# Layer 1 attention: relative-position bias and value band limited to the query rows within reach, with the distance matmuls split by row half

A Trainium2 kernel in raw Bass, reviewed for correctness before it was run.

## The reference

~~~python
import numpy as np
import jax
import jax.numpy as jnp
def _softmax(x, axis=-1):
    return jax.nn.softmax(x, axis=axis)
def _gelu(x):
    return jax.nn.gelu(x, approximate=True)
def _silu(x):
    return jax.nn.silu(x)
def _sigmoid(x):
    return jax.nn.sigmoid(x)
def _layernorm(x, axis=-1, eps=1e-05):
    m = jnp.mean(x, axis=axis, keepdims=True)
    v = jnp.var(x, axis=axis, keepdims=True)
    return (x - m) / jnp.sqrt(v + eps)
def _scatter_add(tgt, idx, src, axis=0):
    return tgt.at[idx].add(src)
def _segment_sum(src, seg, n):
    return jax.ops.segment_sum(src, seg, n)
kernel_name = 'mk_xattn_ffn_d2_seqx_r4_0e161b'
def setup_inputs(seed: int=0):
    np.random.seed(seed)
    _w = jnp.asarray
    def _rec_inputs():
        import jax
        import jax.numpy as jnp
        _rk = jax.random.key(seed)
        x = 7.22e-05 + 1 * jax.random.normal(jax.random.fold_in(_rk, 1), (16, 128, 256), jnp.float32)
        _lenS = 128 - jax.random.randint(jax.random.fold_in(_rk, 7), (16,), 0, max(1, 128 // 4) + 1, jnp.int32)
        _lenS2 = 128 - jax.random.randint(jax.random.fold_in(_rk, 8), (16,), 0, max(1, 128 // 4) + 1, jnp.int32)
        _ctx_1024P = jax.random.normal(jax.random.fold_in(_rk, 11), (16, 16, 256), jnp.float32)
        _ctx_1024c = jax.random.dirichlet(jax.random.fold_in(_rk, 511), 0.3 * jnp.ones((16,), jnp.float32), (16, 128))
        _ctx_1024t = jnp.einsum('bsk,bkd->bsd', _ctx_1024c, _ctx_1024P)
        _ctx_1024t = _ctx_1024t * jax.lax.rsqrt(jnp.mean(jnp.square(_ctx_1024t)) + 1e-12) * 0.953939
        ctx_1024 = 4.13588e-05 + 0.999923 * (_ctx_1024t + 0.3 * jax.random.normal(jax.random.fold_in(_rk, 611), (16, 128, 256), jnp.float32))
        _validS = jnp.arange(128)[None, :] < _lenS[:, None]
        _validS2 = jnp.arange(128)[None, :] < _lenS2[:, None]
        _causal = jnp.tril(jnp.ones((128, 128), dtype=bool))
        mask_Bx1x1xS2_ik0 = jnp.where(jnp.broadcast_to(_validS2[:, None, None, :], (16, 1, 1, 128)), 0, 1).astype(jnp.int32)
        return (x, ctx_1024, mask_Bx1x1xS2_ik0)
    x, ctx_1024, mask_Bx1x1xS2_ik0 = _rec_inputs()
    def _L0_xattn_setup():
        import jax, jax.numpy as jnp
        import numpy as np
        D_MODEL = 256
        N_HEAD = 16
        D_HEAD = D_MODEL // N_HEAD
        SCALE = D_HEAD ** 0.5
        LN_EPS = 1e-06
        def _split_heads(x):
            b, s, _ = x.shape
            return x.reshape(b, s, N_HEAD, D_HEAD).transpose(0, 2, 1, 3)
        key = jax.random.key(seed)
        ks = jax.random.split(key, 8)
        B, S = (4, 512)
        w_std = (2.0 / (D_MODEL + D_MODEL)) ** 0.5 / 2 ** 0.5
        return {'query': jax.random.normal(ks[0], (B, S, D_MODEL), jnp.float32), 'key': jax.random.normal(ks[1], (B, S, D_MODEL), jnp.float32), 'value': jax.random.normal(ks[2], (B, S, D_MODEL), jnp.float32), 'attn_mask': jax.random.randint(ks[3], (B, 1, 1, S), 0, 2, jnp.int32), 'Wq': jax.random.normal(ks[4], (D_MODEL, D_MODEL), jnp.float32) * w_std, 'bq': jnp.zeros((D_MODEL,), jnp.float32), 'Wk': jax.random.normal(ks[5], (D_MODEL, D_MODEL), jnp.float32) * w_std, 'bk': jnp.zeros((D_MODEL,), jnp.float32), 'Wv': jax.random.normal(ks[6], (D_MODEL, D_MODEL), jnp.float32) * w_std, 'bv': jnp.zeros((D_MODEL,), jnp.float32), 'gamma': jnp.ones((D_MODEL,), jnp.float32), 'beta': jnp.zeros((D_MODEL,), jnp.float32)}
    _L0_xattn_all = _L0_xattn_setup()
    _L0_xattn_in = {k: v for k, v in _L0_xattn_all.items() if k in ('Wq', 'bq', 'Wk', 'bk', 'Wv', 'bv', 'gamma', 'beta')}
    del _L0_xattn_all
    def _L0_ffn_setup():
        import jax, jax.numpy as jnp
        import numpy as np
        D, H, N, K = (256, 512, 8, 2)
        B, S = (4, 512)
        key = jax.random.key(seed)
        ks = jax.random.split(key, 4)
        x = jax.random.normal(ks[0], (B, S, D), dtype=jnp.float32)
        Wr = jax.random.normal(ks[1], (N, D), dtype=jnp.float32) / np.sqrt(D)
        br = jnp.zeros((N,), jnp.float32)
        Wl1 = jax.random.normal(ks[2], (N, D, 2 * H), dtype=jnp.float32) / np.sqrt(D)
        bl1 = jnp.zeros((N, 2 * H), jnp.float32)
        Wl2 = jax.random.normal(ks[3], (N, H, D), dtype=jnp.float32) / np.sqrt(H)
        bl2 = jnp.zeros((N, D), jnp.float32)
        biases_N = jnp.zeros((N,), jnp.float32)
        return {'x': x, 'Wr': Wr, 'br': br, 'Wl1': Wl1, 'bl1': bl1, 'Wl2': Wl2, 'bl2': bl2, 'biases_N': biases_N}
    _L0_ffn_all = _L0_ffn_setup()
    _L0_ffn_in = {k: v for k, v in _L0_ffn_all.items() if k in ('Wr', 'br', 'Wl1', 'bl1', 'Wl2', 'bl2', 'biases_N')}
    del _L0_ffn_all
    def _L1_xattn_setup():
        import jax, jax.numpy as jnp
        import numpy as np
        H = 16
        D = 64
        SCALE = D ** (-0.5)
        TEXT = 77
        IMG = 16
        AUD = 32
        MAXREL = 16
        B, NQ, QD = (32, 256, 256)
        INNER = H * D
        def _heads(t):
            return t.reshape(t.shape[0], t.shape[1], H, D)
        key = jax.random.key(seed)
        ks = jax.random.split(key, 14)
        w = lambda k, s: jax.random.normal(k, s, jnp.float32) * 0.02
        return {'x': jax.random.normal(ks[0], (B, NQ, QD), jnp.float32), 'context': jax.random.normal(ks[1], (B, TEXT + IMG + AUD, QD), jnp.float32), 'Wq': w(ks[2], (QD, INNER)), 'Wk': w(ks[3], (QD, INNER)), 'Wv': w(ks[4], (QD, INNER)), 'Wk_ip': w(ks[5], (QD, INNER)), 'Wv_ip': w(ks[6], (QD, INNER)), 'Wk_ap': w(ks[7], (QD, INNER)), 'Wv_ap': w(ks[8], (QD, INNER)), 'Wo': w(ks[9], (INNER, QD)), 'bo': jnp.zeros((QD,), jnp.float32), 'rel_k': w(ks[10], (2 * MAXREL + 1, D)), 'rel_v': w(ks[11], (2 * MAXREL + 1, D)), 'alpha': jnp.zeros((), jnp.float32), 'beta': jnp.zeros((), jnp.float32)}
    _L1_xattn_all = _L1_xattn_setup()
    _L1_xattn_in = {k: v for k, v in _L1_xattn_all.items() if k in ('Wq', 'Wk', 'Wv', 'Wk_ip', 'Wv_ip', 'Wk_ap', 'Wv_ap', 'Wo', 'bo', 'rel_k', 'rel_v', 'alpha', 'beta')}
    del _L1_xattn_all
    def _L1_ffn_setup():
        import jax, jax.numpy as jnp
        import numpy as np
        B, S, D_MODEL, D_HIDDEN = (4, 512, 256, 1024)
        def act_quant(x):
            scale = 127.0 / jnp.clip(jnp.max(jnp.abs(x), axis=-1, keepdims=True), 1e-05)
            return jnp.clip(jnp.round(x * scale), -128, 127) / scale
        def weight_quant(w):
            scale = 1.0 / jnp.clip(jnp.mean(jnp.abs(w)), 1e-05)
            return jnp.clip(jnp.round(w * scale), -1, 1) / scale
        def bit_linear(x, w):
            xq = x + jax.lax.stop_gradient(act_quant(x) - x)
            wq = w + jax.lax.stop_gradient(weight_quant(w) - w)
            return jnp.einsum('bsd,hd->bsh', xq, wq)
        def depthwise_conv1d(x_bcl, w, b):
            y = jax.lax.conv_general_dilated(x_bcl, w, window_strides=(1,), padding=[(1, 1)], dimension_numbers=('NCH', 'OIH', 'NCH'), feature_group_count=x_bcl.shape[1])
            return y + b[None, :, None]
        key = jax.random.key(seed)
        ks = jax.random.split(key, 5)
        lim1 = 1.0 / np.sqrt(D_MODEL)
        lim2 = 1.0 / np.sqrt(D_HIDDEN)
        limc = 1.0 / np.sqrt(3.0)
        return {'x': jax.random.normal(ks[0], (B, S, D_MODEL), dtype=jnp.float32), 'w1': jax.random.uniform(ks[1], (D_HIDDEN, D_MODEL), jnp.float32, -lim1, lim1), 'conv_w': jax.random.uniform(ks[2], (D_HIDDEN, 1, 3), jnp.float32, -limc, limc), 'conv_b': jax.random.uniform(ks[3], (D_HIDDEN,), jnp.float32, -limc, limc), 'w2': jax.random.uniform(ks[4], (D_MODEL, D_HIDDEN), jnp.float32, -lim2, lim2)}
    _L1_ffn_all = _L1_ffn_setup()
    _L1_ffn_in = {k: v for k, v in _L1_ffn_all.items() if k in ('w1', 'conv_w', 'conv_b', 'w2')}
    del _L1_ffn_all
    return {'x': x, 'ctx_1024': ctx_1024, 'mask_Bx1x1xS2_ik0': mask_Bx1x1xS2_ik0, 'L0_xattn_Wq': _L0_xattn_in['Wq'], 'L0_xattn_bq': _L0_xattn_in['bq'], 'L0_xattn_Wk': _L0_xattn_in['Wk'], 'L0_xattn_bk': _L0_xattn_in['bk'], 'L0_xattn_Wv': _L0_xattn_in['Wv'], 'L0_xattn_bv': _L0_xattn_in['bv'], 'L0_xattn_gamma': _L0_xattn_in['gamma'], 'L0_xattn_beta': _L0_xattn_in['beta'], 'L0_ffn_Wr': _L0_ffn_in['Wr'], 'L0_ffn_br': _L0_ffn_in['br'], 'L0_ffn_Wl1': _L0_ffn_in['Wl1'], 'L0_ffn_bl1': _L0_ffn_in['bl1'], 'L0_ffn_Wl2': _L0_ffn_in['Wl2'], 'L0_ffn_bl2': _L0_ffn_in['bl2'], 'L0_ffn_biases_N': _L0_ffn_in['biases_N'], 'L1_xattn_Wq': _L1_xattn_in['Wq'], 'L1_xattn_Wk': _L1_xattn_in['Wk'], 'L1_xattn_Wv': _L1_xattn_in['Wv'], 'L1_xattn_Wk_ip': _L1_xattn_in['Wk_ip'], 'L1_xattn_Wv_ip': _L1_xattn_in['Wv_ip'], 'L1_xattn_Wk_ap': _L1_xattn_in['Wk_ap'], 'L1_xattn_Wv_ap': _L1_xattn_in['Wv_ap'], 'L1_xattn_Wo': _L1_xattn_in['Wo'], 'L1_xattn_bo': _L1_xattn_in['bo'], 'L1_xattn_rel_k': _L1_xattn_in['rel_k'], 'L1_xattn_rel_v': _L1_xattn_in['rel_v'], 'L1_xattn_alpha': _L1_xattn_in['alpha'], 'L1_xattn_beta': _L1_xattn_in['beta'], 'L1_ffn_w1': _L1_ffn_in['w1'], 'L1_ffn_conv_w': _L1_ffn_in['conv_w'], 'L1_ffn_conv_b': _L1_ffn_in['conv_b'], 'L1_ffn_w2': _L1_ffn_in['w2']}
def reference(x, ctx_1024, mask_Bx1x1xS2_ik0, L0_xattn_Wq, L0_xattn_bq, L0_xattn_Wk, L0_xattn_bk, L0_xattn_Wv, L0_xattn_bv, L0_xattn_gamma, L0_xattn_beta, L0_ffn_Wr, L0_ffn_br, L0_ffn_Wl1, L0_ffn_bl1, L0_ffn_Wl2, L0_ffn_bl2, L0_ffn_biases_N, L1_xattn_Wq, L1_xattn_Wk, L1_xattn_Wv, L1_xattn_Wk_ip, L1_xattn_Wv_ip, L1_xattn_Wk_ap, L1_xattn_Wv_ap, L1_xattn_Wo, L1_xattn_bo, L1_xattn_rel_k, L1_xattn_rel_v, L1_xattn_alpha, L1_xattn_beta, L1_ffn_w1, L1_ffn_conv_w, L1_ffn_conv_b, L1_ffn_w2):
    import jax
    import jax.numpy as jnp
    def _L0_xattn_ref(query, key, value, attn_mask, Wq, bq, Wk, bk, Wv, bv, gamma, beta):
        import jax, jax.numpy as jnp
        import numpy as np
        D_MODEL = 256
        N_HEAD = 16
        D_HEAD = D_MODEL // N_HEAD
        SCALE = D_HEAD ** 0.5
        LN_EPS = 1e-06
        def _split_heads(x):
            b, s, _ = x.shape
            return x.reshape(b, s, N_HEAD, D_HEAD).transpose(0, 2, 1, 3)
        q = _split_heads(query @ Wq.T + bq)
        k = _split_heads(key @ Wk.T + bk)
        v = _split_heads(value @ Wv.T + bv)
        scores = jnp.einsum('bhqd,bhkd->bhqk', q, k) / SCALE
        scores = jnp.where(attn_mask == 0, jnp.float32(-1000000000.0), scores)
        w = jax.nn.softmax(scores, axis=-1)
        att = jnp.einsum('bhqk,bhkd->bhqd', w, v)
        b, h, s, d = att.shape
        att = att.transpose(0, 2, 1, 3).reshape(b, s, D_MODEL)
        x = att + key
        mu = jnp.mean(x, axis=-1, keepdims=True)
        var = jnp.mean(jnp.square(x - mu), axis=-1, keepdims=True)
        return (x - mu) / jnp.sqrt(var + LN_EPS) * gamma + beta
    def _L0_ffn_ref(x, Wr, br, Wl1, bl1, Wl2, bl2, biases_N):
        import jax, jax.numpy as jnp
        import numpy as np
        D, H, N, K = (256, 512, 8, 2)
        B, S = (4, 512)
        Bb, Ss, Dd = x.shape
        scores_BSN = jnp.einsum('bsd,nd->bsn', x, Wr) + br
        w_BSN = jax.nn.softmax(scores_BSN, axis=-1)
        _, idx_BSK = jax.lax.top_k(scores_BSN + biases_N[None, None, :], K)
        val_BSK = jnp.take_along_axis(w_BSN, idx_BSK, axis=-1)
        val_BSK = val_BSK / jnp.sum(val_BSK, axis=-1, keepdims=True)
        M = Bb * Ss
        x_MD = x.reshape(M, Dd)
        idx_MK = idx_BSK.reshape(M, K)
        val_MK = val_BSK.reshape(M, K)
        h_NM2H = jnp.einsum('md,ndh->nmh', x_MD, Wl1) + bl1[:, None, :]
        a_NMH, b_NMH = (h_NM2H[..., :H], h_NM2H[..., H:])
        y_NMD = jnp.einsum('nmh,nhd->nmd', jax.nn.silu(a_NMH) * b_NMH, Wl2) + bl2[:, None, :]
        ew_MN = jnp.zeros((M, N), x.dtype)
        ew_MN = ew_MN.at[jnp.arange(M)[:, None], idx_MK].set(val_MK)
        y_MD = jnp.einsum('mn,nmd->md', ew_MN, y_NMD)
        return y_MD.reshape(Bb, Ss, Dd)
    def _L1_xattn_ref(x, context, Wq, Wk, Wv, Wk_ip, Wv_ip, Wk_ap, Wv_ap, Wo, bo, rel_k, rel_v, alpha, beta):
        import jax, jax.numpy as jnp
        import numpy as np
        H = 16
        D = 64
        SCALE = D ** (-0.5)
        TEXT = 77
        IMG = 16
        AUD = 32
        MAXREL = 16
        B, NQ, QD = (32, 256, 256)
        INNER = H * D
        def _heads(t):
            return t.reshape(t.shape[0], t.shape[1], H, D)
        b, nq, _ = x.shape
        q = _heads(x @ Wq)
        ctx_t = context[:, :TEXT]
        ctx_i = context[:, TEXT:TEXT + IMG]
        ctx_a = context[:, TEXT + IMG:]
        k = _heads(ctx_t @ Wk)
        v = _heads(ctx_t @ Wv)
        sim = jnp.einsum('bihd,bjhd->bhij', q, k) * SCALE
        dist = jnp.clip(jnp.arange(TEXT)[None, :] - jnp.arange(nq)[:, None], -MAXREL, MAXREL) + MAXREL
        k2 = rel_k[dist]
        sim = sim + jnp.einsum('bihd,ijd->bhij', q, k2) * SCALE
        attn = jax.nn.softmax(sim, axis=-1)
        out = jnp.einsum('bhij,bjhd->bihd', attn, v)
        out = out + jnp.einsum('bhij,ijd->bihd', attn, rel_v[dist])
        def stream(W_k, W_v, ctx):
            kh = _heads(ctx @ W_k)
            vh = _heads(ctx @ W_v)
            a = jax.nn.softmax(jnp.einsum('bihd,bjhd->bhij', q, kh) * SCALE, axis=-1)
            return jnp.einsum('bhij,bjhd->bihd', a, vh)
        out = out + stream(Wk_ip, Wv_ip, ctx_i) * (jnp.tanh(alpha) + 1.0)
        out = out + stream(Wk_ap, Wv_ap, ctx_a) * (jnp.tanh(beta) + 1.0)
        out = out.reshape(b, nq, INNER)
        return out @ Wo + bo
    def _L1_ffn_ref(x, w1, conv_w, conv_b, w2):
        import jax, jax.numpy as jnp
        import numpy as np
        B, S, D_MODEL, D_HIDDEN = (4, 512, 256, 1024)
        def act_quant(x):
            scale = 127.0 / jnp.clip(jnp.max(jnp.abs(x), axis=-1, keepdims=True), 1e-05)
            return jnp.clip(jnp.round(x * scale), -128, 127) / scale
        def weight_quant(w):
            scale = 1.0 / jnp.clip(jnp.mean(jnp.abs(w)), 1e-05)
            return jnp.clip(jnp.round(w * scale), -1, 1) / scale
        def bit_linear(x, w):
            xq = x + jax.lax.stop_gradient(act_quant(x) - x)
            wq = w + jax.lax.stop_gradient(weight_quant(w) - w)
            return jnp.einsum('bsd,hd->bsh', xq, wq)
        def depthwise_conv1d(x_bcl, w, b):
            y = jax.lax.conv_general_dilated(x_bcl, w, window_strides=(1,), padding=[(1, 1)], dimension_numbers=('NCH', 'OIH', 'NCH'), feature_group_count=x_bcl.shape[1])
            return y + b[None, :, None]
        h = bit_linear(x, w1)
        h = depthwise_conv1d(h.transpose(0, 2, 1), conv_w, conv_b)
        h = h.transpose(0, 2, 1)
        h = jax.nn.silu(h)
        return bit_linear(h, w2)
    x = x + _L0_xattn_ref(_layernorm(x, axis=-1), ctx_1024, ctx_1024, mask_Bx1x1xS2_ik0, L0_xattn_Wq, L0_xattn_bq, L0_xattn_Wk, L0_xattn_bk, L0_xattn_Wv, L0_xattn_bv, L0_xattn_gamma, L0_xattn_beta)
    x = x + _L0_ffn_ref(_layernorm(x, axis=-1), L0_ffn_Wr, L0_ffn_br, L0_ffn_Wl1, L0_ffn_bl1, L0_ffn_Wl2, L0_ffn_bl2, L0_ffn_biases_N)
    x = x + _L1_xattn_ref(_layernorm(x, axis=-1), ctx_1024, L1_xattn_Wq, L1_xattn_Wk, L1_xattn_Wv, L1_xattn_Wk_ip, L1_xattn_Wv_ip, L1_xattn_Wk_ap, L1_xattn_Wv_ap, L1_xattn_Wo, L1_xattn_bo, L1_xattn_rel_k, L1_xattn_rel_v, L1_xattn_alpha, L1_xattn_beta)
    x = x + _L1_ffn_ref(_layernorm(x, axis=-1), L1_ffn_w1, L1_ffn_conv_w, L1_ffn_conv_b, L1_ffn_w2)
    return x
_drawn_inputs = setup_inputs
def setup_inputs(seed=0):
    import zlib
    import numpy as np
    out = dict(_drawn_inputs(seed))
    spreads = {'L0_xattn_bq': (0.0, 0.33),
     'L0_xattn_bk': (0.0, 2.0),
     'L0_xattn_bv': (0.0, 0.1),
     'L0_xattn_gamma': (1.0, 0.2),
     'L0_xattn_beta': (0.0, 0.1),
     'L0_ffn_br': (0.0, 0.1),
     'L0_ffn_bl1': (0.0, 0.1),
     'L0_ffn_bl2': (0.0, 0.1),
     'L0_ffn_biases_N': (0.0, 0.1),
     'L1_xattn_bo': (0.0, 0.1)}
    factors = {'L1_xattn_Wq': 8.0,
     'L1_xattn_Wk': 8.0,
     'L1_xattn_Wk_ip': 8.0,
     'L1_xattn_Wk_ap': 8.0,
     'L1_xattn_rel_k': 44.678,
     'L1_xattn_rel_v': 7.962}
    for name, (base, spread) in spreads.items():
        noise = np.random.default_rng([zlib.crc32(name.encode()), seed]).standard_normal(out[name].shape)
        drawn = base * np.exp(spread * noise) if base else spread * noise
        out[name] = jnp.asarray(drawn.astype(out[name].dtype))
    for name, factor in factors.items():
        out[name] = (out[name] * factor).astype(out[name].dtype)
    return out
~~~

## The kernel before

This version passed the check below.

Parts that the change does not touch are left out, as marked.

~~~python
from contextlib import ExitStack
import itertools
import numpy as np
import concourse.bass as bass
from concourse import mybir
F32 = mybir.dt.float32
BF16 = mybir.dt.bfloat16
I32 = mybir.dt.int32
U32 = mybir.dt.uint32
ALU = mybir.AluOpType
ACT = mybir.ActivationFunctionType
X = mybir.AxisListType.X
P = 128
NB = 16
D = 256
KD = D // P
NH = 16
DH0 = D // NH
STRIP = 32
HPT = P // STRIP
MT0 = NH // HPT
SCALE0 = 1.0 / DH0 ** 0.5
MASKED_PARTS = (-998244352.0, -1753088.0, -2560.0)
assert sum(MASKED_PARTS) == -1.0e9
EPS0 = 1e-6
EPS = 1e-5
TEXT, IMG = 77, 16
MAXREL = 16
BANDW = P + 2 * MAXREL
NE = 8
TOPK = 2
HE = 512
KH = HE // P
ROWS_E = NB * P + P
N_TILES = (NB * P * TOPK + NE * (P - 1)) // P
class Link:
    def __init__(self, eng, sem, per):
        self.eng, self.sem, self.per, self.n, self.base = eng, sem, per, 0, 0
    def begin(self, b):
        self.base, self.n = b * self.per, 0
    def add(self, ins):
        ins.then_inc(self.sem, 1)
# ... lines 43 to 60 left out
def constants():
# ... lines 62 to 73 left out
    c["expert"] = np.tile(e, (P, 1))
    c["list"] = np.tile(e * ROWS_E, (P, 1))
    c["list_part"] = c["list"] / P
    c["sizes"] = np.tile(np.arange(NB, dtype=np.float32) * P, (P, 1))
    c["upto"] = np.tile((e[None, :] <= e[:, None]).astype(np.float32).reshape(1, -1), (P, 1))
    c["tiles"] = np.tile(np.arange(N_TILES, dtype=np.float32), (P, 1))
# ... lines 80 to 82 left out
CONST = constants()
CONST_AT = {}
# ... lines 85 to 88 left out
CONST_W = _at
def layer0(nc, t, shared):
    with ExitStack() as ctx:
        early, used = shared["early"], [0]
        def sb(name, shape, dt=F32):
            n = int(np.prod(shape[1:]))
            if dt != F32 or used[0] + n > early.shape[1]:
                return ctx.enter_context(nc.sbuf_tensor(name, shape, dt))
# ... lines 97 to 103 left out
        def ps(name, shape, dt=F32):
            return ctx.enter_context(nc.psum_tensor(name, shape, dt))
        def sem(name):
            shared["semaphores"].append(nc.alloc_semaphore(name=name))
# ... lines 108 to 176 left out
        text_w = ctx.enter_context(nc.sbuf_tensor("a_text_w", [P, KD, INNER], F32))
        text_c = ctx.enter_context(nc.sbuf_tensor("a_text_c", [P, KD, EARLY_TILES * P], F32))
        text_v = [ctx.enter_context(nc.sbuf_tensor(f"a_text_v{k}", [P, 512], F32)) for k in range(TEXT_BANKS)]
        S = [ps(f"a_S{j}", [P, MT0, P]) for j in range(HPT)]
        M = [ps(f"a_M{j}", [P, 512]) for j in range(2)]
        T = [ps(f"a_T{j}", [P, 512]) for j in range(2)]
# ... lines 183 to 203 left out
        W = [(const[:, :], t["const"], s_const),
# ... lines 205 to 209 left out
        W_LATER = [(wr[:, :, :], t["L0_wrT"].rearrange("(k p) n -> p k n", p=P)),
# ... lines 211 to 216 left out
        LATER_READY = 16 * len(W_LATER)
# ... lines 218 to 374 left out
        def _(act):
# ... lines 376 to 420 left out
            def text_values(halves):
                for n in halves:
                    k, _, rows, bank = text_part(n)
                    act.wait_ge(text_mm, n + 1)
                    since(act, shared["s_text_out"][k], 16 * (n // TEXT_BANKS))
                    nc.scalar.activation(rows, bank, ACT.Copy).then_inc(text_sb, 1)
                    text_store(act, n, text_sb, n + 1 if n < TEXT_BANKS else n - 1)
            project(0, 0)
# ... lines 429 to 613 left out
        def _(dve):
# ... lines 615 to 795 left out
            for n in range(EARLY_HALVES - 4, EARLY_HALVES - 2):
                k, _, rows, bank = text_part(n)
                dve.wait_ge(text_mm, n + 1)
                dve.wait_ge(shared["s_text_out"][k], 16 * (n // TEXT_BANKS))
                nc.vector.tensor_copy(rows, bank).then_inc(text_dv, 1)
def experts(nc, t, shared):
    with ExitStack() as ctx:
        def sb(name, shape, dt=F32):
            return ctx.enter_context(nc.sbuf_tensor(name, shape, dt))
        def ps(name, shape, dt=F32):
            return ctx.enter_context(nc.psum_tensor(name, shape, dt))
        def sem(name):
            shared["semaphores"].append(nc.alloc_semaphore(name=name))
# ... lines 809 to 826 left out
        G = [ps(f"b_G{p}", [P, KH, P]) for p in range(2)]
        U = [ps(f"b_U{p}", [P, KH, P]) for p in range(2)]
        RT = ps("b_RT", [P, KD, P])
        Y = ps("b_Y", [P, D])
# ... lines 831 to 838 left out
        LOOP_FIRST, LOOP_TILES = 2, N_TILES - 3 - 4
# ... lines 840 to 888 left out
        def _(act):
# ... lines 890 to 904 left out
            def steps(n, i, p):
# ... lines 906 to 909 left out
                if isinstance(n, int) and n == 3:
                    at = 0
                    for s, m in SHORT:
                        act.dma_start(shared["short"][:, at:at + KD * NB * m], t[f"short_ctxT{s}"]).then_inc(shared["s_short"], 16)
                        at += KD * NB * m
            by_tile(steps)(act)
# ... lines 916 to 960 left out
        def _(dve):
# ... lines 962 to 981 left out
            def bias_columns(n, p, e):
                since(dve, g["silu"], n - 1)
                nc.vector.tensor_copy(bias[p][:, :], b1[:, bass.ds(e, 1), :].rearrange("p o m -> p (o m)")).then_inc(g["bias_sb"], 1)
            def weights(n, p, h, e, free, done):
                since(dve, free, n - 1)
# ... lines 987 to 1030 left out
HID = 1024
MH = HID // P
W_N = D * HID
LEVELS = 127.0
HALF = P // 2
FLOOR = 1e-5
ROUND = 1.5 * 2.0 ** 23
DH1 = 64
INNER = NH * DH1
MT1 = INNER // P
NREL = 2 * MAXREL + 1
NSTEP = NREL - 1
BH = P // NSTEP
BT = NH // BH
STREAMS = [(0, TEXT), (TEXT, TEXT + IMG), (TEXT + IMG, P)]
NS = len(STREAMS)
SCALE1 = 1.0 / DH1 ** 0.5
RELW = P - 1 + TEXT
REL_LO = P - 1 - MAXREL
LAYER1_PARTS = 16
L1_EARLY = ["Wq", "Wk0", "Wk1", "Wk2", "Wv0", "Wv1"]
HS = NH // 2
MS = MT1 // 2
NPAIR = NB // 2
SHORT = [(s, z - a) for s, (a, z) in enumerate(STREAMS) if s]
NSHORT = P - TEXT
NGROUP = 2
BG = NB // NGROUP
ROWS_OF = [z - a for a, z in STREAMS]
VALUE_TILES = [(s, at, min(at + P, NB * ROWS_OF[s])) for s in range(NS) for at in range(0, NB * ROWS_OF[s], P)]
TEXT_TILES = sum(s == 0 for s, _, _ in VALUE_TILES)
FIRST_TILES = TEXT_TILES + 2
EARLY_TILES, TEXT_BANKS = 4, 4
EARLY_HALVES = 2 * EARLY_TILES
PAIR_TILES = [(m, m + 2) for m in range(0, MT1, 2)]
LOOP_END = NPAIR - 2
BEHIND_TURNS = 4 + 1
AHEAD_TURNS = 1 + 2 + 2
EVEN_TURNS = BEHIND_TURNS + AHEAD_TURNS
ODD_TURNS = BEHIND_TURNS + 4 + AHEAD_TURNS
TO_KEYS = 4 + 1 + 4
PAIR_TURNS = EVEN_TURNS + ODD_TURNS
TURNS_AHEAD = 2 * MT1 + 2 * AHEAD_TURNS + 2 * (len(VALUE_TILES) - EARLY_TILES) + 4
assert PAIR_TURNS % 2 == 0
class Turns:
    def __init__(self):
        self.n, self.bank = 0, 0
    @staticmethod
    def at(i, p):
        return i * PAIR_TURNS + p * EVEN_TURNS + TURNS_AHEAD - BEHIND_TURNS
    def begin(self, b, i, p):
# ... lines 1082 to 1089 left out
class Front:
    def __init__(self, nc, t, shared, sb):
        def sem(name):
            shared["semaphores"].append(nc.alloc_semaphore(name=name))
# ... lines 1094 to 1151 left out
def attention1(nc, t, shared):
    with ExitStack() as ctx:
        def sb(name, shape, dt=F32):
            return ctx.enter_context(nc.sbuf_tensor(name, shape, dt))
        def ps(name, shape, dt=F32):
            return ctx.enter_context(nc.psum_tensor(name, shape, dt))
        def sem(name):
            shared["semaphores"].append(nc.alloc_semaphore(name=name))
# ... lines 1160 to 1216 left out
        short_v = [[pT[2 * k + w][:, :, :].rearrange("p h n -> p (h n)") for w in two] for k in two]
        far = sb("c_far", [P, NH, TEXT])
        band = [sb(f"c_band{p}", [P, NH, NSTEP]) for p in two]
        bandT = sb("c_bandT", [P, BT, P])
        attT = sb("c_attT", [P, MT1, P])
        S = ps("c_S", [P, NH, P])
        T = [ps(f"c_T{k}", [P, 512]) for k in two]
        O = [ps(f"c_O{h}", [P, MS, P]) for h in two]
        rel_d = [nc.dram_tensor(f"rel_windows{p}", (P, NH, RELW), F32, kind="Internal").ap() for p in two]
        prob_d = t["prob_rows"]
        short_kd = nc.dram_tensor("short_keys", (P, MT1, NB * NSHORT), F32, kind="Internal").ap()
        value_d = t["values"]
        s_w = sem("c_weights")
        s_short = shared["s_short"]
        s_text = sem("c_text_context")
        s_kout = [[sem(f"c_short_keys_out{h}{k}") for k in two] for h in range(NGROUP)]
        s_vout = [sem(f"c_short_values_out{k}") for k in two]
        s_kin = sem("c_short_keys_in")
        s_vin = [sem(f"c_values_in{p}") for p in two]
        s_ctx = sem("c_context")
        s_late = sem("c_late_weights")
        s_setup = sem("c_setup")
        s_alpha = sem("c_alpha")
        s_clear = sem("c_clear")
        s_steps = sem("c_rel_steps")
        s_fold = sem("c_fold")
        s_folded = sem("c_folded")
        s_ffn = sem("c_ffn_weights")
        s_sums = sem("c_ffn_sums")
        s_total = sem("c_ffn_total")
        l_ffn = sem("cl_ffn")
        s_in = [sem(f"c_in{p}") for p in two]
        s_pick = [sem(f"c_picked{p}") for p in two]
        s_relout = [sem(f"c_relout{h}") for h in two]
        s_relin = [sem(f"c_relin{p}") for p in two]
        s_pout = [sem(f"c_pout{p}") for p in two]
        s_pin = [sem(f"c_pin{p}") for p in two]
        s_x3 = [sem(f"c_x3out{p}") for p in two]
        names = "filled emptied pick x2 var rstd xn x2b s_mm s_sub s_exp share soft tails bandv pv_mm o_mm o_sb y_mm x3"
        g = {n: sem("c_" + n) for n in names.split()}
        l_front, l_sum, l_pool = (sem("cl_" + n) for n in "front sum pool".split())
        l_softs = [sem(f"cl_soft{h}") for h in range(2)]
        W = [(relT["k"][:, :], t["L1_relk"]), (relT["v"][:, :], t["L1_relv"]),
             (steps_v[:, :], t["L1_relv_rows"]), (first_row[:, :], t["L1_relv_first"].partition_broadcast(P)), (bo[:, :], t["L1_bo"].partition_broadcast(P)),
             (alphas[:, :], t["L1_alphas"].partition_broadcast(P)),
             (taps[:, :, :], t["L1_conv_w"].rearrange("(m p) k -> p m k", p=P))]
        W_READY = 16 * len(W)
        def sheared(d, at, step, parts, width):
            part, head, _ = d.ap
            return bass.AP(d.tensor, d.offset + at, [[part[0] + step, parts], [head[0], NH], [1, width]])
# ... lines 1267 to 1284 left out
        def _(sp):
            def load(b, p):
                sp.dma_start(x_in[p][:, :], rows_of(t["x1"], b)).then_inc(s_in[p], 16)
            def load_context(b, p):
                sp.dma_start(cT[:, :, p, :], rows_of(t["ctxT"], b).rearrange("p (c n) -> p c n", c=KD)[:, :, 0:TEXT]).then_inc(s_ctx, 16)
            def load_keys(b, p):
                sp.dma_start(kT[:, :, p, TEXT:P], short_kd[:, :, bass.ds(b * NSHORT, NSHORT)]).then_inc(s_kin, 16)
            def load_values(b, p):
                for (a, z), d in zip(STREAMS, value_d):
                    sp.dma_start(v[p][a:z, :], d[bass.ds(b * (z - a), z - a)]).then_inc(s_vin[p], 16)
            def rel_in(b, i, p):
                for h in two:
                    apart(sp, s_relout[h], 16 * (b + 1))
                since(sp, g["s_sub"], 2 * (b - 1))
                sp.dma_start(bias[p][:, :, :], sheared(rel_d[p], P - 1, -1, P, TEXT)).then_inc(s_relin[p], 16)
            def prob_out(b, i, p):
                apart(sp, g["soft"], 2 * b + 2)
                since(sp, s_pin[p], 16 * i)
                sp.dma_start(prob_d[p][:, :, MAXREL:MAXREL + TEXT], soft[p][:, :, 0:TEXT]).then_inc(s_pout[p], 16)
            def band_in(b, i, p):
                sp.wait_ge(s_pout[p], 16 * (i + 1))
                sp.dma_start(band[p][:, :, 0:NSTEP - 1], sheared(prob_d[p], 1, 1, P, NSTEP - 1)).then_inc(s_pin[p], 16)
            def store(b, p):
                sp.wait_ge(g["x3"], b + 1)
                sp.dma_start(rows_of(t["x3"], b), x3[p][:, :]).then_inc(s_x3[p], 16)
            for p in two:
                load(p, p)
            for q in two:
                load_context(q, q)
            for dst, src in W:
                sp.dma_start(dst, src).then_inc(s_w, 16)
            for c in range(KD):
                sp.dma_start(text_c[c], t["text_ctxT"][:, c * NB * TEXT:(c + 1) * NB * TEXT]).then_inc(s_text, 16)
            sp.wait_ge(g["x2"], 1)
            load(2, 0)
            sp.wait_ge(g["emptied"], 2 * MT1)
            for name in ("Wv2", "Wo"):
                sp.dma_start(weights[name], t["L1_" + name].rearrange("(k p) n -> p k n", p=P)).then_inc(s_late, 16)
            sp.dma_start(wf[0].rearrange("p (k n) -> p k n", k=KD), t["L1_w1T"].rearrange("(k p) n -> p k n", p=P)).then_inc(s_ffn, 16)
            sp.dma_start(wf[1].rearrange("p (k n) -> p k n", k=MH), t["L1_w2T"].rearrange("(k p) n -> p k n", p=P)).then_inc(s_ffn, 16)
            for out in s_kout[0] + s_kout[1]:
                sp.wait_ge(out, 16 * (MT1 // 2))
            for q in two:
                load_keys(q, q)
            for q in two:
                rel_in(q, 0, q)
            for k in two:
                sp.wait_ge(s_vout[k], 32 * len(VALUE_TILES[EARLY_TILES:][k::2]))
            for out in shared["s_text_out"]:
                sp.wait_ge(out, 16 * EARLY_HALVES // TEXT_BANKS)
            for q in two:
                load_values(q, q)
            apart(sp, g["filled"], TURNS_AHEAD)
            for q in two:
                load_context(2 + q, q)
            def steps(b, i, p, first, last):
                if there(b + 3):
# ... lines 1342 to 1350 left out
                if p == 1 and there(b + 3):
                    apart(sp, g["filled"], Turns.at(i, 1) + TO_KEYS)
                    for q in two:
                        load_context(b + 3 + q, q)
# ... lines 1355 to 1370 left out
        def _(pool):
# ... lines 1372 to 1391 left out
            def normalise(b, p, h):
                hs = slice(h * HS, (h + 1) * HS)
                pool.wait_ge(g["share"], 2 * b + h + 1)
                for s, (a, z) in enumerate(STREAMS):
                    ins = nc.gpsimd.tensor_tensor(soft[p][:, hs, a:z], soft[p][:, hs, a:z],
                                                  share[:, s, hs].unsqueeze(2).to_broadcast([P, HS, z - a]), ALU.mult)
                ins.then_inc(g["soft"], 1)
            def tails(b, p):
                pool.wait_ge(g["soft"], 2 * b + 2)
                since(pool, g["bandv"], b)
                nc.gpsimd.tensor_tensor(far[:, :, :], soft[p][:, :, 0:TEXT],
                                        cst("behind_band").unsqueeze(1).to_broadcast([P, NH, TEXT]), ALU.mult).then_inc(g["tails"], 1)
            nc.gpsimd.memset(feed.round_up[:, :], ROUND).then_inc(feed.s_round, 1)
            for p in two:
                pick_rows(p, 0, p)
                gather(p, p)
            for h in two:
                nc.gpsimd.memset(relw[h][:, :, 0:REL_LO + 1], 0.0).then_inc(s_clear, 1)
            nc.gpsimd.memset(relk[:, :], 0.0).then_inc(s_clear, 1)
            inverse_std(0, 0)
            pick_rows(2, 1, 0)
            gather(2, 0)
            inverse_std(1, 1)
            pool.wait_ge(s_w, W_READY)
            for m in range(MH):
                for k in range(3):
                    nc.gpsimd.tensor_scalar(shared["tap"][:, m, k, :], cst("halves"), taps[:, m, k:k + 1], None, ALU.mult)
            pool.wait_ge(s_folded, 1)
            def steps(b, i, p, first, last):
                residual(b, p)
                if there(b + 2):
                    inverse_std(b + 2, p)
                if there(b + 3):
                    pick_rows(b + 3, i + 1 + p, 1 - p)
                    gather(b + 3, 1 - p)
                for h in range(2):
                    normalise(b, p, h)
                tails(b, p)
            by_batch(steps)(pool)
            for q in two:
# ... lines 1432 to 1434 left out
        def _(act):
            turns = Turns()
            def empty(dst, view, **kw):
                n, k = turns.next()
                act.wait_ge(g["filled"], n + 1)
                nc.scalar.activation(dst, view(T[k]), ACT.Copy, **kw).then_inc(g["emptied"], 1)
            def parts(m):
                return lambda bank: bank[:, :].rearrange("p (m n) -> p m n", m=m)
            def projected(dst, tiles):
                for a, z in tiles:
# ... lines 1445 to 1467 left out
            def values(tiles):
                for k in tiles:
                    s, a, z = VALUE_TILES[k]
                    since(act, s_vout[k % 2], 32 * ((k - EARLY_TILES) // 2))
                    for w in two:
                        empty(short_v[k % 2][w][0:z - a, :], lambda bank: bank[0:z - a, :])
                        act.wait_ge(g["emptied"], turns.n)
                        act.dma_start(value_d[s][a:z, w * 512:(w + 1) * 512], short_v[k % 2][w][0:z - a, :]).then_inc(s_vout[k % 2], 16)
            def rows():
                empty(xT[:, :, :], lambda bank: bank[:, 0:D].rearrange("p (c n) -> p c n", c=KD))
            def windows(b, i, p, halves, at):
                lo, hi = REL_LO + 1, REL_LO + NREL
                for h in halves:
                    n, k = turns.next()
                    act.wait_ge(g["filled"], n + 1)
                    since(act, s_relout[h], 16 * b)
                    r, w = T[k][:, 0:HS * NSTEP].rearrange("p (h r) -> p h r", h=HS), relw[h]
                    nc.scalar.activation(w[:, :, lo:hi], r, ACT.Copy)
                    nc.scalar.activation(w[:, :, hi:RELW], r[:, :, NSTEP - 1:NSTEP].to_broadcast([P, HS, RELW - hi]), ACT.Copy)\
                        .then_inc(g["emptied"], 1)
                    act.wait_ge(g["emptied"], n + 1)
                    since(act, s_relin[p], 16 * i)
                    act.dma_start(rel_d[p][:, h * HS:(h + 1) * HS, at:RELW], w[:, :, at:RELW]).then_inc(s_relout[h], 16)
            def exps(b, p, h):
                act.wait_ge(g["s_sub"], 2 * b + h + 1)
                hs = slice(h * HS, (h + 1) * HS)
                nc.scalar.activation(soft[p][:, hs, :], soft[p][:, hs, :], ACT.Exp).then_inc(g["s_exp"], 1)
            def bands():
                empty(bandT[:, :, :], parts(BT))
            def attended(b):
                since(act, g["y_mm"], b)
                for h in two:
                    act.wait_ge(g["o_mm"], 2 * b + h + 1)
                    nc.scalar.activation(attT[:, h * MS:(h + 1) * MS, :], O[h][:, :, :], ACT.Copy).then_inc(g["o_sb"], 1)
            def probs(k):
                empty(pT[k][:, :, :], parts(4))
            short_keys()
            values(range(EARLY_TILES, TEXT_TILES))
            act.wait_ge(s_clear, 3)
            act.wait_ge(s_w, W_READY)
            nc.scalar.activation(tanhs[:, :], alphas[:, :], ACT.Tanh).then_inc(s_setup, 1)
            for q in two:
                rows()
                values((TEXT_TILES + q,))
                queries(q, two)
                windows(q, 0, q, two, 0)
# ... lines 1514 to 1520 left out
            for out in s_kout[0] + s_kout[1]:
                act.wait_ge(out, 16 * (MT1 // 2))
            def behind():
                for k in range(4):
                    probs(k)
            def steps(b, i, p, first, last):
                turns.begin(b, i, p)
                if isinstance(b, int) and b == 1:
                    for k in two:
                        act.wait_ge(s_vout[k], 32 * len(VALUE_TILES[EARLY_TILES:][k::2]))
                if not first:
                    behind()
# ... lines 1533 to 1564 left out
        def _(pe):
# ... lines 1566 to 1573 left out
            def transposes(parts):
                n, bank = turn()
                for j, part in enumerate(parts):
                    ins = nc.tensor.transpose(bank[0:part.shape[1], j * P:(j + 1) * P], part, ident)
                ins.then_inc(g["filled"], 1)
                return n
            def short_keys():
                for m in range(MT1):
                    for h in range(NGROUP):
                        _, bank = turn()
                        dst = bank[:, 0:BG * NSHORT].rearrange("p (b n) -> p b n", b=BG)
                        for s, n in SHORT:
                            a, z = (e - TEXT for e in STREAMS[s])
                            for c in range(KD):
                                ins = nc.tensor.matmul(dst[:, :, a:z], wk[s][:, c, m * P:(m + 1) * P],
                                                       short_c[s][:, c, h * BG * n:(h + 1) * BG * n].rearrange("p (b n) -> p b n", b=BG),
                                                       start=(c == 0), stop=(c == KD - 1))
                        ins.then_inc(g["filled"], 1)
            def values(tiles):
                for s, a, z in tiles:
                    for w in two:
                        n, bank = turn()
                        for c in range(KD):
                            ins = nc.tensor.matmul(bank[0:z - a, :], value_c[s][c][:, a:z], wv[s][:, c, w * 512:(w + 1) * 512],
                                                   start=(c == 0), stop=(c == KD - 1))
                        ins.then_inc(g["filled"], 1)
            def rows(b, p):
                pe.wait_ge(g["xn"], b + 1)
                return transposes([xn[p][:, c * P:(c + 1) * P] for c in range(KD)])
            def projected(weight):
                for first_tile, end in PAIR_TILES:
                    n, bank = turn()
                    dst = bank[:, 0:(end - first_tile) * 2 * TEXT].rearrange("p (m q n) -> p m q n", q=2, n=TEXT)
                    for m in range(first_tile, end):
                        for c in range(KD):
                            ins = nc.tensor.matmul(dst[:, m - first_tile, :, :], weight[:, c, m * P:(m + 1) * P], cT[:, c, :, :],
                                                   start=(c == 0), stop=(c == KD - 1))
                    ins.then_inc(g["filled"], 1)
            def queries(n_rows):
                taken(n_rows)
                for u in two:
                    n, bank = turn()
                    for j in range(MS):
                        m = u * MS + j
                        for c in range(KD):
                            ins = nc.tensor.matmul(bank[:, j * P:(j + 1) * P], wq[:, c, m * P:(m + 1) * P], xT[:, c, :],
                                                   start=(c == 0), stop=(c == KD - 1))
                    ins.then_inc(g["filled"], 1)
            def context(i):
                pe.wait_ge(s_ctx, 32 * (i + 1))
            def distances(p):
                for u in two:
                    n, bank = turn()
                    for j in range(MS):
                        ins = nc.tensor.matmul(bank[:, j * 2 * NSTEP:(j + 1) * 2 * NSTEP], qT[p][:, u * MS + j, :], relk[:, :],
                                               start=True, stop=True)
                    ins.then_inc(g["filled"], 1)
            def scores(b, i, p, h):
                pe.wait_ge(s_kin, 32 * (i + 1))
                since(pe, g["s_sub"], 2 * (b - 1) + h + 1)
                for j in range(MS):
                    for a in two:
                        r = slice(a * DH1, (a + 1) * DH1)
                        m = h * MS + j
                        ins = nc.tensor.matmul(S[:, h * HS + a * MS + j, :], qT[p][r, m, :], kT[r, m, p, :], start=True, stop=True)
                ins.then_inc(g["s_mm"], 1)
            def probabilities(b, p, k):
                pe.wait_ge(g["soft"], 2 * b + k // 2 + 1)
                return transposes([soft[p][:, 4 * k + j, :] for j in range(4)])
            def weighted(b, p, k, n):
                taken(n)
                if k == 0:
                    since(pe, g["x3"], b)
                for j in range(4):
                    head = 4 * k + j
                    u, a = j // 2, j % 2
                    ins = nc.tensor.matmul(O[u][a * DH1:(a + 1) * DH1, k, :], v[p][:, head * DH1:(head + 1) * DH1], pT[k][:, j, :],
                                           start=(k == 0), stop=False)
                ins.then_inc(g["pv_mm"], 1)
            def bands(b, i, p):
                pe.wait_ge(g["bandv"], b + 1)
                pe.wait_ge(s_pin[p], 16 * (i + 1))
                return transposes([band[p][:, q * BH:(q + 1) * BH, :].rearrange("p h r -> p (h r)") for q in range(BT)])
            def band_values(n_bands):
                taken(n_bands)
                for q in range(BT):
                    for u in two:
                        for a in two:
                            r = slice((2 * u + a) * NSTEP, (2 * u + a + 1) * NSTEP)
                            ins = nc.tensor.matmul(O[u][a * DH1:(a + 1) * DH1, q, :], steps_v[r, :], bandT[r, q, :],
                                                   start=False, stop=(q == BT - 1), tile_position=(r.start, a * DH1))
                        if q == BT - 1:
                            ins.then_inc(g["o_mm"], 1)
            def output(b):
                pe.wait_ge(g["o_sb"], 2 * b + 2)
                y = O[0][:, 0:KD, :].rearrange("p k n -> p (k n)")
                for m in range(MT1):
                    ins = nc.tensor.matmul(y, attT[:, m % 2 * MS + m // 2, :], wo[:, m, :], start=(m == 0), stop=(m == MT1 - 1))
                ins.then_inc(g["y_mm"], 1)
            fold_y = S[:, HS:HS + KD, :].rearrange("p k n -> p (k n)")
            def fold():
                pe.wait_ge(s_steps, 3)
                for m in range(MT1):
                    ins = nc.tensor.matmul(fold_y, first_v[:, :], wo[:, m, :], start=(m == 0), stop=(m == MT1 - 1))
                ins.then_inc(s_fold, 1)
            pe.wait_ge(s_short, 16 * len(SHORT))
            short_keys()
            pe.wait_ge(s_text, 16 * KD)
            values(VALUE_TILES[EARLY_TILES:TEXT_TILES])
            for q in two:
                n_rows = rows(q, q)
                values(VALUE_TILES[TEXT_TILES + q:TEXT_TILES + q + 1])
                queries(n_rows)
                pe.wait_ge(s_steps, 3)
                distances(q)
            pe.wait_ge(s_sums, 2)
            nc.tensor.matmul(O[0][:, 0, 0:2], cst("ones"), wsum[:, :], start=True, stop=True).then_inc(s_total, 1)
            pe.wait_ge(s_late, 32)
            fold()
# ... lines 1693 to 1739 left out
        def _(dve):
# ... lines 1741 to 1764 left out
            def less_max(b, i, p, h):
                lk = soft_l[h]
                lk.begin(b)
                hs = slice(h * HS, (h + 1) * HS)
                dve.wait_ge(s_relin[p], 16 * (i + 1))
                since(dve, s_pout[p], 16 * i)
                since(dve, g["tails"], b - 1)
# ... lines 1772 to 1797 left out
            def ends(b, p):
                dve.wait_ge(g["tails"], b + 1)
                nc.vector.tensor_reduce(band[p][:, :, NSTEP - 1], far[:, :, :], X, ALU.add).then_inc(g["bandv"], 1)
            def output(b, i, p):
                dve.wait_ge(g["y_mm"], b + 1)
# ... lines 1803 to 1815 left out
            ins.then_inc(s_steps, 1)
            nc.vector.tensor_tensor(steps_v[:, :], steps_v[:, :], first_row[:, :], ALU.subtract).then_inc(s_steps, 1)
            nc.vector.tensor_copy(first_v[:, :], relT["v"][:, 0:1].to_broadcast([P, P])).then_inc(s_steps, 1)
            dve.wait_ge(s_ffn, 32)
            for k in two:
                nc.vector.tensor_reduce(wsum[:, k:k + 1], wf[k], X, ALU.add, apply_absolute_value=True).then_inc(s_sums, 1)
            dve.wait_ge(s_setup, 1)
            nc.vector.memset(coef[:, 0, :], 1.0).then_inc(s_alpha, 1)
# ... lines 1824 to 1834 left out
            dve.wait_ge(s_fold, 1)
            nc.vector.tensor_tensor(bo[:, :], S[:, HS:HS + KD, :].rearrange("p k n -> p (k n)"), bo[:, :], ALU.add).then_inc(s_folded, 1)
            def steps(b, i, p, first, last):
                less_max(b, i, p, 0)
# ... lines 1839 to 1856 left out
def feed_forward(nc, t, shared, out):
    with ExitStack() as ctx:
        def sb(name, shape, dt=F32):
            return ctx.enter_context(nc.sbuf_tensor(name, shape, dt))
        def ps(name, shape, dt=F32):
            return ctx.enter_context(nc.psum_tensor(name, shape, dt))
        def sem(name):
            shared["semaphores"].append(nc.alloc_semaphore(name=name))
# ... lines 1865 to 1889 left out
        H = ps("d_H", [P, MH, P])
        CV = [ps(f"d_CV{k}", [P, 512]) for k in range(4)]
        Y = ps("d_Y", [P, 512])
        R = ps("d_R", [P, 4, P])
# ... lines 1894 to 1916 left out
        def rows_of(d, b):
            return d[bass.ds(b, 1)].rearrange("o p d -> (o p) d")
        def tiles_of(half):
            return [(half * 2 + u + cross * MH // 2, cross, CV[half * 2 + cross][:, u * P:(u + 1) * P]) for u in two for cross in two]
        block = ctx.enter_context(nc.Block())
# ... lines 1922 to 1965 left out
        def _(act):
# ... lines 1967 to 1970 left out
            def steps_sb(b):
                act.wait_ge(g["row1_mm"], b + 1)
                since(act, g["h"], b)
                nc.scalar.activation(row1[:, :], R1, ACT.Copy, scale=wunit[:, 0:1]).then_inc(g["row1_sb"], 1)
            def activate(b, p, half):
                if isinstance(b, int) and b == 0 and half == 0:
                    act.wait_ge(s_w, 16)
                act.wait_ge(g["cv_mm"], 2 * b + half + 1)
                since(act, g["rounded"], b - 1)
                for m, _, region in tiles_of(half):
# ... lines 1981 to 1986 left out
            def whole_columns(b, p):
                act.wait_ge(g["scaled"], b + 1)
                since(act, g["gi"], b)
                nc.scalar.activation(whole[:, :, :].rearrange("p (a u) n -> p a u n", u=2),
                                     act_h[p][:, :, :, :].rearrange("p a n u -> p a u n"), ACT.Identity, bias=round_up[:, 0:1]).then_inc(g["rounded"], 1)
            def output(b, i, p):
                act.wait_ge(g["y_mm"], b + 1)
# ... lines 1994 to 2016 left out
        def _(pe):
            pe.wait_ge(s_id, 1)
            def transposes(b, p):
# ... lines 2020 to 2026 left out
                ins.then_inc(g["xt_mm"], 1)
                nc.tensor.matmul(R1, unit1[p][:, 0:1].to_broadcast([P, P]), ident, start=True, stop=True).then_inc(g["row1_mm"], 1)
            def hidden(b):
                pe.wait_ge(g["xt_sb"], b + 1)
# ... lines 2031 to 2034 left out
                ins.then_inc(g["h_mm"], 1)
            def convolve(b, p, half):
                if half == 0:
                    pe.wait_ge(g["h"], b + 1)
# ... lines 2039 to 2054 left out
            def scales(b):
                pe.wait_ge(g["inv2"], b + 1)
                nc.tensor.matmul(R2, inv2[:, 0:1].to_broadcast([P, P]), ident, start=True, stop=True).then_inc(g["row2_mm"], 1)
            def output(b):
                pe.wait_ge(g["gi"], b + 1)
# ... lines 2060 to 2135 left out
def build(nc, t, out, phases="ABC"):
    with ExitStack() as ctx:
        def sb(name, shape, dt=F32):
            return ctx.enter_context(nc.sbuf_tensor(name, shape, dt))
        shared = {
# ... lines 2141 to 2151 left out
            "s_experts": ctx.enter_context(nc.semaphore("s_experts")),
            "s_layer1": ctx.enter_context(nc.semaphore("s_layer1")),
            "s_short": ctx.enter_context(nc.semaphore("s_short")),
            "short": sb("short_context", [P, KD * NB * NSHORT]),
            "s_text_out": [ctx.enter_context(nc.semaphore(f"s_text_out{k}")) for k in range(TEXT_BANKS)],
# ... lines 2157 to 2167 left out
        t["lists"] = nc.dram_tensor("expert_lists", (NE * ROWS_E, D), F32, kind="Internal").ap()
        t["expert_out"] = nc.dram_tensor("expert_out", (N_TILES * P, D), F32, kind="Internal").ap()
        t["x1"] = nc.dram_tensor("rows_after_attention", (NB, P, D), F32, kind="Internal").ap()
        t["x3"] = nc.dram_tensor("rows_after_attention_1", (NB, P, D), F32, kind="Internal").ap()
        t["values"] = [nc.dram_tensor(f"values{s}", (NB * n, INNER), F32, kind="Internal").ap() for s, n in enumerate(ROWS_OF)]
        t["prob_rows"] = [nc.dram_tensor(f"prob_rows{p}", (P, NH, BANDW), F32, kind="Internal").ap() for p in range(2)]
        with ExitStack() as moe:
            for name, shape in (("w1", [P, NE, KD, 2 * HE]), ("w2", [P, NE, KH, D]), ("b1", [P, NE, 2 * KH])):
                shared[name] = moe.enter_context(nc.sbuf_tensor("moe_" + name, shape, F32))
            def load_experts(eng, e, half):
                s = shared["s_experts"]
                def one(a):
                    return a[bass.ds(e, 1)]
                rows = slice(half * P, (half + 1) * P)
                eng.dma_start(shared["w1"][:, bass.ds(e, 1), half, :], one(t["L0_Wl1"])[:, rows].rearrange("e p n -> p e n")).then_inc(s, 16)
                ks = slice(half * KH // 2, (half + 1) * KH // 2)
                eng.dma_start(shared["w2"][:, bass.ds(e, 1), ks, :].rearrange("p o k n -> p (o k) n"),
                              one(t["L0_Wl2"])[:, half * HE // 2:(half + 1) * HE // 2].rearrange("e (k p) n -> p (e k) n", p=P)).then_inc(s, 16)
            shared["experts_ready"] = 16 * 4 * NE
            shared["load_experts"] = load_experts
# ... lines 2188 to 2233 left out
def kernel(**inputs):
# ... lines 2235 to 2238 left out
    t = {n: nc.dram_tensor("in_" + n, a.shape, mybir.dt.from_np(a.dtype), kind="ExternalInput").ap() for n, a in arrays.items()}
    out = nc.dram_tensor("out", (NB, P, D), F32, kind="ExternalOutput").ap()
# ... lines 2241 to 2244 left out
~~~

## The change

Text has 77 keys and relative distances clip at 16, so query rows from 92 on see only the folded first distance. Their relative bias and band probabilities are zero. The change moves only the first `NEAR = 96` rows through the two DRAM shears, zeroes the remaining rows of `bias` and `band` once on GpSimd, and runs the band matmuls over 96 columns. The distance matmuls are also issued as two 64-column tiles of the PE array.

~~~diff
--- before.py
+++ after.py
@@ -26,8 +26,9 @@
 EPS = 1e-5
 TEXT, IMG = 77, 16
 MAXREL = 16
 BANDW = P + 2 * MAXREL
+NEAR = -(-(TEXT + MAXREL - 1) // 16) * 16
 NE = 8
 TOPK = 2
 HE = 512
 KH = HE // P
@@ -1237,8 +1238,9 @@
         s_late = sem("c_late_weights")
         s_setup = sem("c_setup")
         s_alpha = sem("c_alpha")
         s_clear = sem("c_clear")
+        s_far = sem("c_far_rows")
         s_steps = sem("c_rel_steps")
         s_fold = sem("c_fold")
         s_folded = sem("c_folded")
         s_ffn = sem("c_ffn_weights")
@@ -1295,16 +1297,16 @@
             def rel_in(b, i, p):
                 for h in two:
                     apart(sp, s_relout[h], 16 * (b + 1))
                 since(sp, g["s_sub"], 2 * (b - 1))
-                sp.dma_start(bias[p][:, :, :], sheared(rel_d[p], P - 1, -1, P, TEXT)).then_inc(s_relin[p], 16)
+                sp.dma_start(bias[p][0:NEAR, :, :], sheared(rel_d[p], P - 1, -1, NEAR, TEXT)).then_inc(s_relin[p], 16)
             def prob_out(b, i, p):
                 apart(sp, g["soft"], 2 * b + 2)
                 since(sp, s_pin[p], 16 * i)
-                sp.dma_start(prob_d[p][:, :, MAXREL:MAXREL + TEXT], soft[p][:, :, 0:TEXT]).then_inc(s_pout[p], 16)
+                sp.dma_start(prob_d[p][0:NEAR, :, MAXREL:MAXREL + TEXT], soft[p][0:NEAR, :, 0:TEXT]).then_inc(s_pout[p], 16)
             def band_in(b, i, p):
                 sp.wait_ge(s_pout[p], 16 * (i + 1))
-                sp.dma_start(band[p][:, :, 0:NSTEP - 1], sheared(prob_d[p], 1, 1, P, NSTEP - 1)).then_inc(s_pin[p], 16)
+                sp.dma_start(band[p][0:NEAR, :, 0:NSTEP - 1], sheared(prob_d[p], 1, 1, NEAR, NSTEP - 1)).then_inc(s_pin[p], 16)
             def store(b, p):
                 sp.wait_ge(g["x3"], b + 1)
                 sp.dma_start(rows_of(t["x3"], b), x3[p][:, :]).then_inc(s_x3[p], 16)
             for p in two:
@@ -1325,8 +1327,9 @@
             for out in s_kout[0] + s_kout[1]:
                 sp.wait_ge(out, 16 * (MT1 // 2))
             for q in two:
                 load_keys(q, q)
+            sp.wait_ge(s_far, 4)
             for q in two:
                 rel_in(q, 0, q)
             for k in two:
                 sp.wait_ge(s_vout[k], 32 * len(VALUE_TILES[EARLY_TILES:][k::2]))
@@ -1415,8 +1418,13 @@
             pool.wait_ge(s_w, W_READY)
             for m in range(MH):
                 for k in range(3):
                     nc.gpsimd.tensor_scalar(shared["tap"][:, m, k, :], cst("halves"), taps[:, m, k:k + 1], None, ALU.mult)
+            for p in two:
+                nc.gpsimd.memset(band[p][:, :, :], 0.0).then_inc(s_far, 1)
+            pool.wait_ge(g["filled"], 2 * MT1 + 2 * (TEXT_TILES - EARLY_TILES))
+            for p in two:
+                nc.gpsimd.memset(bias[p][:, :, :], 0.0).then_inc(s_far, 1)
             pool.wait_ge(s_folded, 1)
             def steps(b, i, p, first, last):
                 residual(b, p)
                 if there(b + 2):
@@ -1486,9 +1494,9 @@
                     nc.scalar.activation(w[:, :, hi:RELW], r[:, :, NSTEP - 1:NSTEP].to_broadcast([P, HS, RELW - hi]), ACT.Copy)\
                         .then_inc(g["emptied"], 1)
                     act.wait_ge(g["emptied"], n + 1)
                     since(act, s_relin[p], 16 * i)
-                    act.dma_start(rel_d[p][:, h * HS:(h + 1) * HS, at:RELW], w[:, :, at:RELW]).then_inc(s_relout[h], 16)
+                    act.dma_start(rel_d[p][0:NEAR, h * HS:(h + 1) * HS, at:RELW], w[0:NEAR, :, at:RELW]).then_inc(s_relout[h], 16)
             def exps(b, p, h):
                 act.wait_ge(g["s_sub"], 2 * b + h + 1)
                 hs = slice(h * HS, (h + 1) * HS)
                 nc.scalar.activation(soft[p][:, hs, :], soft[p][:, hs, :], ACT.Exp).then_inc(g["s_exp"], 1)
@@ -1623,11 +1631,12 @@
                 pe.wait_ge(s_ctx, 32 * (i + 1))
             def distances(p):
                 for u in two:
                     n, bank = turn()
-                    for j in range(MS):
-                        ins = nc.tensor.matmul(bank[:, j * 2 * NSTEP:(j + 1) * 2 * NSTEP], qT[p][:, u * MS + j, :], relk[:, :],
-                                               start=True, stop=True)
+                    for j, a in itertools.product(range(MS), two):
+                        half = slice(a * DH1, (a + 1) * DH1)
+                        ins = nc.tensor.matmul(bank[half, j * 2 * NSTEP:(j + 1) * 2 * NSTEP], qT[p][:, u * MS + j, half], relk[:, :],
+                                               start=True, stop=True, tile_position=(0, a * DH1))
                     ins.then_inc(g["filled"], 1)
             def scores(b, i, p, h):
                 pe.wait_ge(s_kin, 32 * (i + 1))
                 since(pe, g["s_sub"], 2 * (b - 1) + h + 1)
@@ -1659,9 +1668,9 @@
                 for q in range(BT):
                     for u in two:
                         for a in two:
                             r = slice((2 * u + a) * NSTEP, (2 * u + a + 1) * NSTEP)
-                            ins = nc.tensor.matmul(O[u][a * DH1:(a + 1) * DH1, q, :], steps_v[r, :], bandT[r, q, :],
+                            ins = nc.tensor.matmul(O[u][a * DH1:(a + 1) * DH1, q, 0:NEAR], steps_v[r, :], bandT[r, q, 0:NEAR],
                                                    start=False, stop=(q == BT - 1), tile_position=(r.start, a * DH1))
                         if q == BT - 1:
                             ins.then_inc(g["o_mm"], 1)
             def output(b):
~~~

## The check

The check is the build for the chip, then a run in the instruction-level simulator with its race detector on. The run must end, and the outputs must be finite and agree with the reference within bounds. The ways it can end:

A. it passes
B. a data race: two accesses to the same memory (SBUF, PSUM or DRAM) that nothing orders, a PSUM bank conflict among them
C. a semaphore race: a wait that different increments can meet, or an increment or clear that is not ordered with a wait and can change what the wait sees
D. deadlock or hang: instructions wait on each other for ever, whether the build finds the cycle, the simulator stops, or the run times out
E. NaN or inf turns up in an output or on the way
F. wrong values: finite, but they differ from the reference by more than the check allows
G. a read of memory that was never written or still holds another tile's data, or an access out of bounds
H. the build refuses the kernel: no space, an operand or instruction that the hardware rules do not allow, or a check of the builder such as low-precision accumulation
I. the chip stops the program with an error

## The review, before the run

**Row bound.** `NEAR` evaluates to `-((-92)//16)*16` = 96. Bias row i reads window columns 127-i+j, and the zero region is columns 0..111. Row 92 with j=76 reaches column 111, so every row from 92 on is all zero. For the band, column r of row i is key j = i+r-15. Row 91 is the last with a key below 77. Rows 96..127 are therefore truly zero.

**Shear bounds.** The bias shear over 96 rows touches columns 32..203 of `RELW` = 204, all inside rows 0..95. The first `windows(q, 0, q, two, 0)` writes those rows from column 0. The band shear ends at column 126 of 160. No DRAM row from 96 up is read. The DMAs have 96 partitions and still complete with 16.

**`bias` memset.** `text_c[c]` is 1232 floats wide, the same as `bias[p]`, and the new wait implies that they share memory. PE increments `filled` 2*8 = 16 times in `short_keys`. It adds 2*(10-4) = 12 in the text `values`, which makes 28. The wait `2 * MT1 + 2 * (TEXT_TILES - EARLY_TILES)` is 28. Later value tiles belong to the short streams and read `short_c`. PE is the only producer of `filled`, and it had waited for `s_text`, so the memset follows both the load and the last read.

**`s_far`.** Four Pool increments meet `sp.wait_ge(s_far, 4)`, which precedes every `rel_in` and, in SP order, every `band_in`. DVE reaches `bias` through `s_relin`, and its write of band column 31 comes later still. PE reaches `band` through `s_pin` and `bandv`. All of these follow the memsets.

**Deadlock.** Turns 1..28 need PE, ACT, the context loads issued earlier, and ACT's own stores. None needs Pool's later work or SP past the new wait. Pool's existing `s_folded` wait does not depend on `rel_in`.

**Stale rows over trips.** `band_in` writes rows 0..95 and columns 0..30. `ends` writes column 31 for all rows, and `behind_band` makes that 0 above row 76. Rows 96..127 therefore stay zero for all 16 batches. For `bias` this also needs `less_max` never to write back into it. Its body is left out. Its opening waits on `s_pout` and `tails` protect `soft`, which points to `soft` as the destination.

**PSUM `O`.** `weighted` writes all 128 columns of each slot, with `start` only at k=0. The band matmuls add to 96 of those columns, where the written bits are set. Columns 96..127 keep the complete weighted sum. Slots 0..2 never carried a `stop` of their own before either.

**Distances.** `qT[p][:, m, half]` has K=128 and M=64, and the output partitions equal `half`, so column tile `a * DH1` matches. Each `start=True` clears only its two quadrants, and nothing accumulates across j. The increment sits on the last matmul, and the Trainium skill page "TensorE: Matmul & The Clock Gate" says that matmuls complete in program order. `weighted` already writes 64-partition halves, and `band_values` already passes `tile_position` in fp32.

**Least trusted place.** This is `nc.gpsimd.memset(band[p][:, :, :], 0.0)`, which waits for nothing that concerns `band`. Before the change, the first write to `band` came after all the setup. If the hidden short-key staging borrows `band`, the memset would race with those stores. `band` is its own allocation, declared after `short_v`, and no shown view borrows it. ACT's final `s_kout` wait suggests that the staging lies in a buffer ACT itself writes.

**Build.** One more semaphore is allocated and there is no new SBUF. `itertools` is already imported. Memsets cover all partitions, so no odd start partition appears.

Chances: A 79%, B 7%, C 1%, D 2%, E 1%, F 5%, G 2%, H 3%, I 0%.

Forecast: A

## The result

The version passed the check. It also gave the right result on a Trainium2 chip.

## Which parts matter

Each of these was run through the same check:

- the change without its part at lines 1303 to 1306 (from `sp.dma_start(prob_d[p][:, :, MAXREL:MAXREL + TEXT], soft[p][:, :, 0:TE`) of the kernel before: passed the check
- the change without its part at lines 1329 to 1419 (from `for q in two:`) of the kernel before: passed the check

## Why

The full version passed in the simulator with its race detector on. The places below carried the most risk.

**The row bound.** `NEAR` is 96. Bias row i, key j reads window column 127-i+j, and columns 0 to 111 are cleared by `nc.gpsimd.memset(relw[h][:, :, 0:REL_LO + 1], 0.0)`. Row 91 with j=76 reads column 112, the first that can be nonzero. Row 92 reads at most 111. A bound taken from `TEXT` alone, 77 rounded up to 80, would have lost real biases: row 80 with j=76 reads column 123.

**DRAM rows.** `act.dma_start(rel_d[p][0:NEAR, ...` writes 96 rows, and the shear with `NEAR` parts reads only rows 0 to 95. Narrowing the store but not the shear would have read DRAM rows that were never written. In the probability path, putting `prob_out` and `band_in` back to all rows also passed. That narrowing saves traffic and does not change the result within the check.

**The `bias` memset.** The equal width of `text_c[c]` and `bias[p]`, 1232 floats, and the new wait suggest shared memory; the allocation lines are left out. The count fits: `short_keys` adds 16 to `filled`, and six text tiles with two halves each add 12. The wait is for 28. PE had already waited for `s_text`, so load and last read are both behind it. A wait for 16 alone would have left PE's text reads unordered with the memset, if the memory is shared. `sp.wait_ge(s_far, 4)` then stands in front of every `rel_in`.

**No cycle.** In the code shown, PE reaches 28 with the text load that SP issues earlier in its code than the new wait, with the short context that ACT loads in `experts`, and with banks that ACT empties. None of these needs Pool's later work.

**PSUM in `band_values`.** `weighted` writes all 128 columns of each slot, and the band matmuls then add to columns 0 to 95. Columns 96 to 127 keep the weighted sum. The band matmul also reads only `bandT[r, q, 0:NEAR]`, so band rows from 96 up cannot reach `O` through it, whatever finite values they hold.

**`distances`.** Output partitions, stationary columns and `tile_position=(0, a * DH1)` all follow `a`. Each matmul is a complete sum, so clearing written bits in its own quadrants loses nothing. The increment is on the last matmul issued.

**What the runs do not settle.** The change without the four memsets and without SP's wait also passed. For `band` the narrowed matmul explains this, provided the old bytes were finite. For `bias` it does not: correct scores need zeros in rows 96 to 127, unless those rows are not used as they appear to be. Either the bytes were harmless, or stale finite values moved the output less than the check allows, or the left-out part of `less_max` treats those rows otherwise. No run shown separates these. So the memsets are sound by argument, but this check does not show that they are needed. The narrowed bias transfer, the split distance matmuls and the narrowed band matmuls were not run one at a time.

## On a chip

The version also gave the right result on a Trainium2 chip, so this pass carried over in that run. A simulator pass alone would leave open how the written bits behave on silicon when matmuls write half the partitions of a bank; the Trainium skill page "PSUM — Partial Sum Buffer" says that they are kept per quadrant and column and that mistakes there raise no error.

## The review in hindsight

The forecast was right. Two steps decided it: the row bound worked out from both shears, and the count of 28 on `filled`, which put the `bias` memset behind PE's last read of the text context.

The review gave its least trust to `nc.gpsimd.memset(band[p][:, :, :], 0.0)`, which has no wait about `band`. Its answer rested on `band` being its own allocation and on a guess about where the short-key staging lies. The clean run of the race detector supports that answer.

One gap lies beside "Rows 96..127 therefore stay zero for all 16 batches." The sentence agrees with the code shown, but the review did not ask whether both buffers need the zeros. For `band` finite bytes would do, since the matmul reads only `bandT[r, q, 0:NEAR]`, a line in the diff, while the transposes in `bands` still read all rows. The run without the memsets passed, which fits this for `band` and leaves the need for them in `bias` unproven.

## What to carry to other kernels

When a transfer is narrowed to the rows that can be nonzero, work out the last such row from the index formula of every shear, and check that writer and reader shrink together. For the rows left over, follow each consumer: one that is narrowed too does not read them, while one that still reads all rows, such as the transposes in `bands`, needs at least finite values in them (the check can also refuse a read of memory that was never written or still holds another tile's data), and needs the zeros if what it reads there reaches the result. A check that passes with the clearing left out, as here, does not show that the clearing is needed or that it is superfluous.
